# A change to a kernel

A Trainium2 kernel in raw Bass for eight cores. Each change is traced through the code before it is run; then its result is given, and at the end why.

## The inputs

From the reference program:

~~~python
kernel_name = 'mk_seq_postln_d1_jaxref_1024_5d4c30'
~~~

The reference program's inputs, by name, type and shape, before any split over the cores:

~~~text
L0_attn_hidden_states: float32 [16, 2048, 1024]
L0_attn_ln1_g: float32 [1024]
L0_attn_ln1_b: float32 [1024]
L0_attn_wq: float32 [1024, 1024]
L0_attn_bq: float32 [1024]
L0_attn_wk: float32 [1024, 1024]
L0_attn_bk: float32 [1024]
L0_attn_wv: float32 [1024, 1024]
L0_attn_bv: float32 [1024]
L0_attn_wproj: float32 [1024, 1024]
L0_attn_bproj: float32 [1024]
L0_attn_ln2_g: float32 [1024]
L0_attn_ln2_b: float32 [1024]
L0_attn_w1: float32 [1024, 4096]
L0_attn_b1: float32 [4096]
L0_attn_w2: float32 [4096, 1024]
L0_attn_b2: float32 [1024]
L0_ffn_router_w: float32 [8, 1024]
L0_ffn_Wg: float32 [8, 2816, 1024]
L0_ffn_Wu: float32 [8, 2816, 1024]
L0_ffn_Wd: float32 [8, 1024, 2816]
~~~

## The kernel

This version passes the check below. Parts that the changes do not touch are left out, as marked.

~~~python
import numpy as np
import ml_dtypes
from contextlib import ExitStack
import concourse.bass as bass
import concourse.mybir as mybir
from concourse.bass_utils import run_bass_kernel_spmd
from concourse.bass import IndirectOffsetOnAxis
from concourse.alu_op_type import AluOpType as ALU
F32 = mybir.dt.float32
BF16 = mybir.dt.bfloat16
I32 = mybir.dt.int32
U32 = mybir.dt.uint32
AF = mybir.ActivationFunctionType
AX = mybir.AxisListType
HID = 1024
HD = 64
EPS = 1e-5
E_EXP = 8
I_MOE = 2816
I_FFN = 4096
KB = 1024
TB = 128
SKIP = float(1 << 22)
NW1, NW2 = 4, 2
NWC = NW1 + NW2
def windows_for(S):
    return [(max(0, i - 128), min(S, i + 384)) for i in range(0, S, 256)]
def alpha_table(S):
    wins = windows_for(S)
    nw = len(wins)
    al = np.arange(256, dtype=np.float64) / 255.0
    row = np.zeros(512 * nw, dtype=np.float64)
    for w, (start, end) in enumerate(wins):
        L = end - start
        ov = 0 if w == 0 else 256
# ... lines 36 to 43 left out
    row = np.concatenate([row[0:1024], row[512 * (nw - 1):]])
    out = np.broadcast_to(row.astype(np.float32), (128, 1536))
    return np.ascontiguousarray(out.astype(ml_dtypes.bfloat16))
def build_program(S=2048, NSEQ=2):
    nc = bass.Bass("TRN2", target_bir_lowering=False)
    NT = S // 128
    NFB = NSEQ * S // 512
    wins = windows_for(S)
    NW = len(wins)
    NTOK = NSEQ * S
    NTA = NTOK // 128
    NBLK = 2 * NTOK // TB + E_EXP - 1
    INFO_ROWS = E_EXP * NTOK + NBLK * TB
# ... lines 57 to 62 left out
    wq = din("wq", [HID, HID], F32)
# ... lines 64 to 73 left out
    d_alpha = din("c_alpha", [128, 1536], BF16)
    d_sel = din("c_sel", [128, 32 * 128], BF16)
# ... lines 76 to 93 left out
    info_hbm = nc.dram_tensor("info_hbm", [INFO_ROWS, 4], I32, kind="Internal").ap()
# ... lines 95 to 98 left out
    with ctx:
        base = (nc.sbuf_base + 31) // 32 * 32
        def place(name, shape, dtype, offset):
            return nc.alloc_sbuf_tensor_at(name, list(shape), dtype, offset=base + offset)
        def sem(name):
            return ctx.enter_context(nc.semaphore(name))
        PB = 200 * KB
        ident = place("ident", [128, 128], BF16, PB)
        ones = place("ones", [128, 128], BF16, PB + 256)
# ... lines 108 to 111 left out
        spot = {"at": PB + 960}
        def small(name, width, dtype):
            at = spot["at"]
            spot["at"] = at + (width * (2 if dtype is BF16 else 4) + 31) // 32 * 32
            return place(name, [128, width], dtype, at)
        c_ln1 = small("c_ln1", 16, F32)
        mx = small("mx", 48, F32)
        nm = [small(f"nm{b}", 128, BF16) for b in range(2)]
# ... lines 120 to 141 left out
        rowi = [small(f"rowi{b}", 8, I32) for b in range(2)]
        info_o = [small(f"info_o{b}", 32, I32) for b in range(2)]
        info_g = [small(f"info_g{b}", 4, I32) for b in range(4)]
# ... lines 145 to 158 left out
        same = small("same", 72, F32)
        wbs = small("wbs", 72, F32)
        wbd = small("wbd", 72, F32)
        vidx = small("vidx", 72, I32)
        W1 = 32 * KB
        xnT = place("xnT", [128, 8 * S], BF16, 0)
# ... lines 165 to 184 stand in the diff
        c_bproj = place("bproj", [128, HID], F32, W1 + 20 * KB)
        c_b2c = place("b2c", [128, HID], F32, W1 + 24 * KB)
        c_pb2 = place("pb2", [128, HID], F32, W1 + 28 * KB)
        xbA = [place(f"xbA{b}", [128, HID], F32, W1 + 32 * KB + b * 4 * KB) for b in range(2)]
        w1s = place("w1s", [128, 8 * I_FFN], BF16, 0)
        w2s = place("w2s", [128, 32 * HID], BF16, 64 * KB)
        h1T = place("h1T", [128, 32 * 512], BF16, 128 * KB)
        xn2T = place("xn2T", [128, 8 * 512], BF16, 160 * KB)
        xn2 = [place(f"xn2{b}", [128, HID], BF16, 168 * KB + b * 2 * KB) for b in range(2)]
        o_in = [place(f"o_in{b}", [128, HID], BF16, 172 * KB + b * 2 * KB) for b in range(4)]
        rt = [place(f"rt{b}", [128, HID], F32, 180 * KB + b * 4 * KB) for b in range(3)]
        x1b = [place(f"x1b{b}", [128, HID], BF16, 192 * KB + b * 2 * KB) for b in range(2)]
        x1T = [place(f"x1T{b}", [128, HID], BF16, 196 * KB + b * 2 * KB) for b in range(2)]
        wup = [place(f"wup{c}", [128, 11264], BF16, c * 22 * KB) for c in range(NW1)]
        wdn = [place(f"wdn{c}", [128, 11264], BF16, (88 + c * 22) * KB) for c in range(NW2)]
        xgt = [place(f"xgt{b}", [128, HID], BF16, 132 * KB + b * 2 * KB) for b in range(2)]
        xgT = [place(f"xgT{b}", [128, HID], BF16, 136 * KB + b * 2 * KB) for b in range(2)]
# ... lines 202 to 204 left out
        rg = [place(f"rg{b}", [128, HID], F32, 156 * KB + b * 4 * KB) for b in range(2)]
        outb = [place(f"outb{b}", [128, HID], F32, 164 * KB + b * 4 * KB) for b in range(2)]
        widx = place("widx", [128, NBLK * NWC], I32, 172 * KB)
# ... lines 208 to 210 left out
        pp = [ctx.enter_context(nc.psum_tensor(f"pp{i}", [128, 1024], F32)) for i in range(4)]
        psb = [pp[i // 2][:, 512 * (i % 2):512 * (i % 2) + 512] for i in range(8)]
        pbT = psb[7].bitcast(BF16)
        pbX = [psb[6].bitcast(BF16), pbT]
        pbL = psb[3].bitcast(BF16)
# ... lines 216 to 221 left out
        s_bv = sem("bv_in")
# ... lines 223 to 227 left out
        s_e0 = sem("ln1_transpose_out")
        s_w = [sem(f"w_in{b}") for b in range(2)]
        s_qkmm = sem("qkv_mm")
        s_qkev = sem("qk_out")
        s_vev = sem("v_out")
        s_mxm = sem("row_scores_mm")
        s_mxr = sem("row_max")
        s_nm = sem("row_max_tile")
        s_mtr = sem("row_max_transposed")
        s_mte = sem("row_max_out")
        s_ac = sem("att_const_in")
# ... lines 239 to 245 stand in the diff
        s_xu = [sem(f"xu_in{b}") for b in range(2)]
        s_pmm = sem("proj_mm")
        s_pev = sem("proj_out")
        s_pst = [sem(f"proj_stored{b}") for b in range(2)]
        s_w1 = [sem(f"w1_in{c}") for c in range(8)]
# ... lines 251 to 298 left out
        def stage_end(eng, who):
            n = stages["n"].get(who, 0) + 1
            stages["n"][who] = n
            eng.drain().then_inc(s_stage, 1)
            eng.wait_ge(s_stage, 5 * n)
# ... lines 304 to 316 stand in the diff
                                 (c_b1, d_b1), (c_tri, d_tri), (c_iota, d_iota), (c_ln2, d_ln2), (c_ln1, d_ln1)):
                    sp.dma_start(out=dst[:], in_=src).then_inc(s_const, 16)
            for tt in range(NT):
                n = s * NT + tt
# ... lines 321 to 331 stand in the diff
                b = n % 2
                v.wait_ge(*x_in(n))
                for h in range(2):
                    v.bn_stats(bst1[:, 6 * h:6 * h + 6], x0t[n % 3][:, 512 * h:512 * h + 512])
                v.drain()
                v.bn_aggr(mv1[b][:], bst1[:])
                v.drain()
                v.tensor_scalar(var1[b][:], mv1[b][:, 1:2], EPS, None, ALU.add).then_inc(s_var1, 1)
            def norm(tt):
                n = s * NT + tt
                b = n % 2
                v.wait_ge(s_rs1, n + 1)
                if n >= 2:
                    v.wait_ge(s_t0, n - 1)
                v.tensor_scalar(xn1[b][:], x0t[n % 3][:], mv1[b][:, 0:1], rs1[b][:],
                                ALU.subtract, ALU.mult).then_inc(s_xn1, 1)
# ... lines 348 to 354 stand in the diff
                    return
                for part in range(0 if j else 1, 3 if j < NKV - 1 else 2):
# ... lines 357 to 383 stand in the diff
                for b in range(2):
                    v.memset(nm[b][:], 0.0)
            stats(0)
            for tt in range(4):
# ... lines 388 to 394 stand in the diff
                    stats(4 * tb + 4 + i // 4)
                if tb < 3 and i % 4 == 2:
# ... lines 397 to 406 stand in the diff
                n = s * NT + tt
                a.wait_ge(s_t0, n + 1)
                for kk in range(8):
                    lo = S * kk + 128 * tt
                    i = a.activation(xnT[:, lo:lo + 128], pbL[:, 128 * kk:128 * kk + 128], AF.Identity,
                                     bias=c_ln1[:, 8 + kk:9 + kk], scale=c_ln1[:, kk:kk + 1])
                i.then_inc(s_e0, 1)
            def row_max_out(t):
                n = s * NT + t
                a.wait_ge(s_mtr, n + 1)
                a.activation(mT[:, 128 * t:128 * t + 128], pbL[:, 0:128], AF.Copy).then_inc(s_mte, 1)
            if s == 0:
                a.wait_ge(s_zero, 1)
                a.dma_start(out=info_hbm.rearrange("(p n) f -> p (n f)", p=128), in_=skipt[:]).then_inc(s_zst, 16)
# ... lines 421 to 423 left out
            for G in range(96):
                tb, i = G // 16, G % 16
                if G < 64:
                    dst, bias = (qT, c_bq) if i < 8 else (kT, c_bk)
                    j = i % 8
# ... lines 429 to 492 stand in the diff
            if s == 0:
                t.wait_ge(s_const, 16 * 9)
            for tt in range(4):
                ln1_rows(tt)
            for G in range(96):
                tb, i, pk = G // 16, G % 16, G % 3
                if i == 0 and tb < 4:
                    t.wait_ge(s_e0, s * NT + 4 * tb + 4)
                if G == 0:
                    t.wait_ge(s_w[0], 16 * (2 * s + 1))
                if G == 8:
                    t.wait_ge(s_w[1], 16 * (s + 1))
                if G == 64:
                    t.wait_ge(s_w[0], 16 * (2 * s + 2))
                if G >= 67:
# ... lines 508 to 516 stand in the diff
                        m = t.matmul(psb[pk], wb[:, 1024 * kk + 128 * j:1024 * kk + 128 * j + 128],
                                     xnT[:, S * kk + 512 * tb:S * kk + 512 * tb + 512],
                                     start=(kk == 0), stop=(kk == 7))
                    else:
                        tt, ob = (G - 64) // 2, G % 2
                        m = t.matmul(psb[pk], xnT[:, S * kk + 128 * tt:S * kk + 128 * tt + 128],
                                     wbuf[0][:, 1024 * kk + 512 * ob:1024 * kk + 512 * ob + 512],
# ... lines 524 to 537 stand in the diff
        tiles_to = np.concatenate([[0], np.cumsum([ktiles[w] for w, hp in units])]).astype(int).tolist()
        NS = tiles_to[-1]
        def sp_att(sp, s):
            pass
        w_up2, wub2, w_dn2, wdb2 = (w.rearrange("r (a c) -> (r a) c", c=512).rearrange("(q a) c -> q (a c)", a=4)
                                    for w in (w_up, wub_hbm, w_dn, wdb_hbm))
        NCU, NCD = E_EXP * NW1 * 11 // 2, E_EXP * NW2 * 11 // 2
        w12 = [(w1b_hbm.rearrange("r (a c) -> (r a) c", c=2048), w1.rearrange("r (a c) -> (r a) c", c=2048)),
# ... lines 546 to 553 stand in the diff
                g.wait_ge(s_cv[i % 4], 16 * (i // 4))
            if i < NCF:
                (dst, src), r = w12[i // 16], 128 * (i % 16)
            elif i < NCF + NCU:
                dst, src, r = wub2, w_up2, 128 * (i - NCF)
            else:
                dst, src, r = wdb2, w_dn2, 128 * (i - NCF - NCU)
            g.dma_start(out=dst[r:r + 128, :], in_=src[r:r + 128, :]).then_inc(s_cv[i % 4], 16)
        def pool_att(g, s):
            g.dma_start(out=wbufP[:].rearrange("p (kk o) -> p kk o", kk=8),
# ... lines 564 to 575 stand in the diff
                    k = 128 * (16 * (w % 2) + 2 * hp + r)
                    t.matmul(dst[:, 512 * r:512 * r + L], c_sel[64 * r:64 * r + 64, k:k + 128],
                             mT[64 * r:64 * r + 64, start:end], start=True, stop=False)
                for r in range(2):
# ... lines 580 to 585 stand in the diff
                L, n = end - start, s * NU + u
                if kt == 0 and n >= 2:
# ... lines 588 to 613 stand in the diff
                n = s * NU + u
                b = n % 2
                if step == 0:
# ... lines 617 to 624 stand in the diff
            for u, (w, hp) in enumerate(units):
                L, n = wins[w][1] - wins[w][0], s * NU + u
                for kt in range(ktiles[w]):
                    m = s * NS + tiles_to[u] + kt
                    if kt == 0 and n >= 2:
                        a.wait_ge(s_av, n - 1)
                    a.wait_ge(s_sc, m + 1)
                    a.activation(ex[n % 2][kt][:].rearrange("p (r q) -> p r q", r=2)[:, :, 0:L],
                                 pp[m % 2][:].rearrange("p (r q) -> p r q", r=2)[:, :, 0:L], AF.Exp,
# ... lines 634 to 645 stand in the diff
                v.wait_ge(s_wr, n + 1)
# ... lines 647 to 662 stand in the diff
            for tt in range(NT):
                b, n = tt % 2, s * NT + tt
                sp.wait_ge(s_pev, 2 * n + 2)
                sp.dma_start(out=base_hbm[128 * n:128 * n + 128, :], in_=base_t[b][:]).then_inc(s_pst[b], 16)
                sp.dma_start(out=o_hbm[128 * n:128 * n + 128, :], in_=o_bf[b][:]).then_inc(s_pst[b], 16)
            for b in range(2):
                sp.wait_ge(s_pst[b], 32 * (s + 1) * NT // 2)
        def act_proj(a, s):
            for tt in range(NT):
                if tt >= 2:
                    a.wait_ge(s_pev, s * 2 * NT + 2 * (tt - 1))
                a.dma_start(out=x0t2[tt % 2][:], in_=x[s, 128 * tt:128 * tt + 128, :]).then_inc(s_xu[tt % 2], 16)
        def dve_proj(v, s):
            v.wait_ge(s_pc, 32 * (s + 1))
            v.tensor_add(c_pb2[:], c_bproj[:], c_b2c[:])
# ... lines 678 to 685 stand in the diff
                    pk = (g + 1) % 2
                    lo, hi = 512 * ob, 512 * ob + 512
                    v.wait_ge(s_pmm, s * 2 * NT + g + 1)
                    if ob == 0 and s * NT + tt >= 2:
                        v.wait_ge(s_pst[b], 32 * (s * NT // 2 + tt // 2))
# ... lines 691 to 696 stand in the diff
                tt, ob, pk = g // 2, g % 2, (g + 1) % 2
                if g >= 2:
                    t.wait_ge(s_pev, s * 2 * NT + g - 1)
                for kk in range(8):
                    i = t.matmul(psb[pk][:], ctxT[:, S * kk + 128 * tt:S * kk + 128 * tt + 128],
                                 wbufP[:, 1024 * kk + 512 * ob:1024 * kk + 512 * ob + 512],
                                 start=(kk == 0), stop=(kk == 7))
                i.then_inc(s_pmm, 1)
        def sp_ffn(sp):
            def o_rows(k):
                for ti in range(4):
                    n = 4 * k + ti
                    if k:
                        sp.wait_ge(s_xn, n - 3)
                    sp.dma_start(out=o_in[ti][:], in_=o_hbm[128 * n:128 * n + 128, :]).then_inc(s_oin[ti], 16)
            def base_rows(n):
                if n >= 3:
                    sp.wait_ge(s_rst[n % 3], 16 * (n // 3))
                    sp.wait_ge(s_x1b, n - 2)
                sp.dma_start(out=rt[n % 3][:], in_=base_hbm[128 * n:128 * n + 128, :]).then_inc(s_bs[n % 3], 16)
# ... lines 717 to 719 left out
            for k in range(NFB):
                if k + 1 < NFB:
                    o_rows(k + 1)
                for ti in range(4):
                    n = 4 * k + ti
                    sp.wait_ge(s_x1, n + 1)
                    sp.dma_start(out=r_hbm[128 * n:128 * n + 128, :], in_=rt[n % 3][:]).then_inc(s_rst[n % 3], 16)
                    sp.wait_ge(s_x1b, n + 1)
                    sp.dma_start(out=xb_hbm[128 * n:128 * n + 128, :], in_=x1b[n % 2][:]).then_inc(s_xst[n % 2], 16)
                    if n + 3 < NTA:
                        base_rows(n + 3)
            for b in range(3):
                sp.wait_ge(s_rst[b], 16 * ((NTA + 2 - b) // 3))
            for b in range(2):
                sp.wait_ge(s_xst[b], 16 * NTA // 2)
        def act_ffn(a):
# ... lines 736 to 744 left out
            for k in range(NFB):
                for ii in range(32):
                    a.wait_ge(s_f1, 32 * k + ii + 1)
                    a.activation(h1T[:, 512 * ii:512 * ii + 512], psb[(40 * k + ii) % 4][:], AF.Gelu,
# ... lines 749 to 755 left out
        pbY = psb[6][:].bitcast(BF16)
        def pe_ffn(t):
            def ln2_rows(n):
# ... lines 759 to 761 left out
                for j in range(8):
                    i = t.transpose(pbT[:, 128 * j:128 * j + 128], xn2[n % 2][:, 128 * j:128 * j + 128], ident[:])
# ... lines 764 to 779 left out
            def rank(k):
# ... lines 781 to 784 left out
                t.matmul(psb[4][:, 32:64], ones[:], maskb[:], start=True, stop=True).then_inc(s_rk, 1)
# ... lines 786 to 829 left out
        def dve_ffn(v):
            def stats2(k):
# ... lines 832 to 839 left out
                v.tensor_scalar(var2[:], mv2[:].rearrange("p (t f) -> p t f", f=2)[:, :, 1], EPS, None,
                                ALU.add).then_inc(s_var2, 1)
            def norm2(n):
# ... lines 843 to 846 left out
                v.tensor_scalar(xn2[n % 2][:], o_in[ti][:], mv2[:, 2 * ti:2 * ti + 1], rs2[:, ti:ti + 1],
                                ALU.subtract, ALU.mult).then_inc(s_xn, 1)
# ... lines 849 to 855 left out
            def ffn_out(k, gi):
# ... lines 857 to 861 left out
                v.tensor_tensor(ap, psb[(40 * k + 32 + gi) % 4][:], ap, ALU.add).then_inc(s_f2ev, 1)
                v.drain()
                v.bn_stats(bst[:, 6 * h:6 * h + 6], ap)
            def ln3(n):
# ... lines 866 to 869 left out
                v.tensor_scalar(var_e[b][:], mv[b][:, 1:2], EPS, None, ALU.add).then_inc(s_var3, 1)
                v.wait_ge(s_rs3, n + 1)
                v.tensor_scalar(rt[n % 3][:], rt[n % 3][:], mv[b][:, 0:1], rst[b][:],
                                ALU.subtract, ALU.mult).then_inc(s_x1, 1)
# ... lines 874 to 882 left out
            def route(k):
# ... lines 884 to 889 left out
                v.tensor_copy(lg4[:], psb[5][:, 0:32]).then_inc(s_lgc, 1)
# ... lines 891 to 908 left out
                v.tensor_tensor(maskb[:].rearrange("p (t e) -> p t e", t=4), ohv[:, :, 0, :], ohv[:, :, 1, :],
                                ALU.add).then_inc(s_rmk, 1)
# ... lines 911 to 923 left out
                for ti in range(4):
                    dst = bases[:, 8 * ti + 8:8 * ti + 16] if ti < 3 else base8[:]
# ... lines 926 to 1048 left out
        def pool_moe(g, bc_info, bc_wu, bc_wd, bc_tok):
# ... lines 1050 to 1053 left out
            def down_in(b, c):
                at = NWC * b + NW1 + c
# ... lines 1056 to 1121 left out
        def pe_moe(t):
# ... lines 1123 to 1140 left out
            for b in range(NBLK):
                xT = xgT[b % 2]
                t.wait_ge(s_te, 7 * b if b else 1)
                for c in range(NG):
# ... lines 1145 to 1147 left out
                    for kk in range(8):
                        piece, at = (8 * c + kk) // NU8, (8 * c + kk) % NU8
# ... lines 1150 to 1175 left out
        def act_moe(a):
            def x_rows(b):
                m = 7 * b - 1 if b else 0
                a.wait_ge(s_xtr, b + 1)
                a.activation(xgT[b % 2][:], pbX[m % 2], AF.Copy).then_inc(s_te, 1)
            def h_rows(b, j):
# ... lines 1182 to 1184 left out
                a.activation(hT[:, 512 * j:512 * j + w], pbX[m % 2][:, 0:w], AF.Copy).then_inc(s_te, 1)
# ... lines 1186 to 1201 left out
        def dve_moe(v):
            def finish(b):
                v.wait_ge(s_rstd, b + 1)
                if b >= 2:
                    v.wait_ge(s_ysc[b % 2], 16 * (b // 2))
                v.tensor_scalar(outb[b % 2][:], rg[b % 2][:], mv[b % 2][:, 0:1], rst[b % 2][:],
                                ALU.subtract, ALU.mult).then_inc(s_ob, 1)
            for b in range(NBLK):
                for j in range(6):
                    if j == 2 and b:
                        finish(b - 1)
                    n = 6 * b + j
                    w = 512 if j < 5 else 256
                    ups = psb[(NG * b + 2 * j + 1) % 4][:, 0:512] if j < 5 else psb[(NG * b + 10) % 4][:, 256:512]
                    v.wait_ge(s_silu, n + 1)
                    v.wait_ge(s_p1, NG * b + min(2 * j + 2, NG))
                    v.tensor_tensor(h_tm[:, 512 * j:512 * j + w], silu_t[n % 2][:, 0:w], ups,
                                    ALU.mult).then_inc(s_h, 1)
                v.wait_ge(s_rg[b % 2], 16 * (b // 2 + 1))
                for half in range(2):
                    ap = rg[b % 2][:, 512 * half:512 * half + 512]
                    v.wait_ge(s_dn, 2 * b + half + 1)
                    v.scalar_tensor_tensor(ap, psb[4 + half][:], info_g[b % 4][:, 3:4].bitcast(F32), ap,
                                           ALU.mult, ALU.add).then_inc(s_dev, 1)
# ... lines 1226 to 1230 left out
                v.tensor_scalar(var_e[b % 2][:], mv[b % 2][:, 1:2], EPS, None, ALU.add).then_inc(s_var, 1)
            finish(NBLK - 1)
        block = ctx.enter_context(nc.Block())
        @block.tensor
        def pe_program(t):
            with nc.allow_low_precision(reason="bf16 operands per problem tolerance"):
                for s in range(NSEQ):
# ... lines 1238 to 1247 left out
        def act_program(a):
            with nc.allow_low_precision(reason="bf16 operands per problem tolerance"):
                for s in range(NSEQ):
# ... lines 1251 to 1260 left out
        def dve_program(v):
            with nc.allow_low_precision(reason="bf16 operands per problem tolerance"):
                for s in range(NSEQ):
# ... lines 1264 to 1274 left out
        def pool_program(g):
            bc_info = g.to_reg(INFO_ROWS - 1)
            bc_wu = g.to_reg(E_EXP * NW1 * 128 - 1)
            bc_wd = g.to_reg(E_EXP * NW2 * 128 - 1)
            bc_tok = g.to_reg(NTOK - 1)
            for s in range(NSEQ):
                pool_qkv(g, s)
# ... lines 1282 to 1287 stand in the diff
            pool_moe(g, bc_info, bc_wu, bc_wd, bc_tok)
        @block.sync
        def sp_program(sp):
            for s in range(NSEQ):
                sp_qkv(sp, s)
                stage_end(sp, "sp")
                sp_att(sp, s)
                stage_end(sp, "sp")
                sp_proj(sp, s)
                stage_end(sp, "sp")
            sp_ffn(sp)
            stage_end(sp, "sp")
# ... lines 1300 to 1306 left out
def iota_table(ntok):
# ... lines 1308 to 1314 left out
    t[:, 152:216] = np.tril(np.ones((8, 8), np.float32)).reshape(1, 64)
# ... lines 1316 to 1333 left out
def _prep_inputs(kw, shard_x, w_up, w_dn):
    bf = ml_dtypes.bfloat16
    rep = lambda a: np.ascontiguousarray(
        np.broadcast_to(np.asarray(a, np.float32), (128, a.shape[-1])))
    S = shard_x.shape[1]
    m = {
        "x": np.ascontiguousarray(shard_x, dtype=np.float32),
        "wq": np.ascontiguousarray(kw["L0_attn_wq"], np.float32),
# ... lines 1342 to 1350 left out
        "c_ones": np.ones((128, 128), dtype=np.float32).astype(bf),
        "c_alpha": alpha_table(S),
        "c_sel": sel_table(),
# ... lines 1354 to 1357 left out
        "c_bv": rep(kw["L0_attn_bv"]),
# ... lines 1359 to 1370 left out
def kernel(**kw):
    x_full = np.asarray(kw["L0_attn_hidden_states"], np.float32)
    B, S, _ = x_full.shape
# ... lines 1374 to 1380 left out
~~~

## The check

Each version is built for the chip and then run in the instruction-level simulator with its race detector on. The run must end, and the outputs must be finite and agree with the reference within bounds. A version can fail by a data race, a semaphore race, a deadlock, NaN or inf, wrong values, a read of memory that it has not written, or a refusal by the build. The simulator fills memory that was never written with NaN and refuses most reads of bytes that still belong to an earlier tile.

## Change 1, to the kernel above

~~~diff
--- before.py
+++ after.py
@@ -165,20 +165,20 @@
         ctxT = place("ctx", [128, 8 * S], BF16, 0)
         qT = place("qT", [128, 8 * S], BF16, W1)
         kT = place("kT", [128, 8 * S], BF16, W1 + 32 * KB)
-        v_aug = place("v_aug", [128, NT * 1536], BF16, 96 * KB)
-        wbuf = [place(f"wbuf{b}", [128, 8 * 1024], BF16, 144 * KB + b * 16 * KB) for b in range(2)]
-        skipt = place("skipt", [128, INFO_ROWS * 4 // 128], I32, 144 * KB)
-        x0t = [place(f"x0t{b}", [128, HID], F32, 176 * KB + b * 4 * KB) for b in range(3)]
-        xn1 = [place(f"xn1{b}", [128, HID], BF16, 188 * KB + b * 2 * KB) for b in range(2)]
-        c_bv = place("bv", [128, HID], F32, 192 * KB)
-        mT = place("mT", [128, S], BF16, 196 * KB)
-        ex = [[place(f"ex{b}{kt}", [128, 1024], BF16, (144 + 8 * b + 2 * kt) * KB) for kt in range(4)]
+        v_tm = place("v_tm", [128, NT * 1024], BF16, 96 * KB)
+        wbuf = [place(f"wbuf{b}", [128, 8 * 1024], BF16, 128 * KB + b * 16 * KB) for b in range(2)]
+        skipt = place("skipt", [128, INFO_ROWS * 4 // 128], I32, 128 * KB)
+        ex = [[place(f"ex{b}{kt}", [128, 1024], BF16, (128 + 8 * b + 2 * kt) * KB) for kt in range(4)]
               for b in range(2)]
-        c_sel = place("sel_row", [128, 32 * 128], BF16, 160 * KB)
-        c_alpha = place("alpha", [128, 1536], BF16, 168 * KB)
-        tmp256 = [place(f"tmp{b}", [128, 256], BF16, 171 * KB + b * 512) for b in range(2)]
-        rec = [place(f"rec{b}", [128, 512], F32, 172 * KB + b * 2 * KB) for b in range(2)]
-        wbufP = place("wbufP", [128, 8 * 1024], BF16, 176 * KB)
+        wbufP = place("wbufP", [128, 8 * 1024], BF16, 144 * KB)
+        x0t = [place(f"x0t{b}", [128, HID], F32, 160 * KB + b * 4 * KB) for b in range(3)]
+        xn1 = [place(f"xn1{b}", [128, HID], BF16, 172 * KB + b * 2 * KB) for b in range(2)]
+        c_bv = place("bv", [128, HID], F32, 176 * KB)
+        mT = place("mT", [128, S], BF16, 180 * KB)
+        c_sel = place("sel_row", [128, 32 * 128], BF16, 184 * KB)
+        c_alpha = place("alpha", [128, 1536], BF16, 192 * KB)
+        tmp256 = [place(f"tmp{b}", [128, 256], BF16, 195 * KB + b * 512) for b in range(2)]
+        rec = [place(f"rec{b}", [128, 512], F32, 196 * KB + b * 2 * KB) for b in range(2)]
         base_t = [place(f"base{b}", [128, HID], F32, W1 + b * 4 * KB) for b in range(2)]
         o_bf = [place(f"obf{b}", [128, HID], BF16, W1 + 8 * KB + b * 2 * KB) for b in range(2)]
         x0t2 = [place(f"x0u{b}", [128, HID], F32, W1 + 12 * KB + b * 4 * KB) for b in range(2)]
@@ -239,7 +239,10 @@
         s_sc = sem("score_mm")
         s_ex = sem("exp_out")
         s_av = sem("value_mm")
+        s_ln = sem("den_read")
         s_wr = sem("den_inverse")
+        s_xa = sem("x_plus_bproj")
+        s_rr = sem("right_scores_even")
         s_ctx = sem("ctx_read")
         s_wp = sem("wproj_in")
         s_pc = sem("proj_const_in")
@@ -304,13 +307,11 @@
         def key_block(j):
             return max(0, 256 * j - 128), min(S, 256 * j + 128)
         NKV = S // 256 + 1
-        NF = 16 * NT
+        TQ = 9
+        NPQ = 8 * TQ
+        NFS = 2 * NPQ + 24 * (NT - 1 - TQ) + 16
         def x_in(n):
             return s_x0[n % 3], 16 * (n // 3 + 1)
-        def fills(G):
-            if G < 32:
-                return (0, 0) if G < 16 else (G - 16, G - 15)
-            return min(NF, 16 + 4 * (G - 32)), min(NF, 20 + 4 * (G - 32))
         def sp_qkv(sp, s):
             if s == 0:
                 for dst, src in ((ident, d_ident), (ones, d_ones), (c_bq, d_bq), (c_bk, d_bk),
@@ -321,11 +322,24 @@
                 if n >= 3:
                     sp.wait_ge(s_xn1, n - 2)
                 sp.dma_start(out=x0t[n % 3][:], in_=x[s, 128 * tt:128 * tt + 128, :]).then_inc(s_x0[n % 3], 16)
-                if tt == 3:
+                if s == 0 and tt == 3:
                     sp.dma_start(out=c_bv[:], in_=d_bv).then_inc(s_bv, 16)
-            sp.wait_ge(s_qkmm, s * 96 + 64)
-            sp.dma_start(out=c_sel[:], in_=d_sel).then_inc(s_ac, 16)
-            sp.dma_start(out=c_alpha[:], in_=d_alpha).then_inc(s_ac, 16)
+            if s == 0:
+                sp.dma_start(out=c_sel[:], in_=d_sel).then_inc(s_ac, 16)
+                sp.dma_start(out=c_alpha[:], in_=d_alpha).then_inc(s_ac, 16)
+        def row_max_tile(v, s, t):
+            n, j = s * NT + t, (t + 1) // 2
+            parts = mx[:].rearrange("p (h b) -> p h b", b=3)
+            dst = nm[n % 2][:].rearrange("p (r a h) -> p r a h", r=2, a=4)
+            if n >= 2:
+                v.wait_ge(s_mtr, n - 1)
+            v.drain()
+            for part in range(0 if j else 1, 2 if j < NKV - 1 else 1):
+                i = v.tensor_tensor(dst[:, :, (j - 1 + part) % 2, :],
+                                    parts[:, :, part].unsqueeze(1).broadcast_to([128, 2, 16]),
+                                    parts[:, :, part + 1].unsqueeze(1).broadcast_to([128, 2, 16]), ALU.max)
+            i.then_inc(s_nm, 1)
+            v.drain()
         def dve_qkv(v, s):
             def stats(tt):
                 n = s * NT + tt
@@ -348,7 +362,7 @@
             def row_max(f):
                 t, h = f // 16, f % 16
                 j = (t + 1) // 2
-                v.wait_ge(s_mxm, s * NF + f + 1)
+                v.wait_ge(s_mxm, s * NFS + f + 1)
                 if 2 <= j <= NKV - 3:
                     v.tensor_reduce(mx[:, 3 * h:3 * h + 3], pp[2 + f % 2][:, 0:768].rearrange("p (b k) -> p b k", b=3),
                                     AX.X, ALU.max).then_inc(s_mxr, 1)
@@ -357,27 +371,11 @@
                     lo, hi = (e - (256 * j - 384) for e in key_block(j - 1 + part))
                     i = v.tensor_reduce(mx[:, 3 * h + part:3 * h + part + 1], pp[2 + f % 2][:, lo:hi], AX.X, ALU.max)
                 i.then_inc(s_mxr, 1)
-            def row_max_tile(t):
-                n, j = s * NT + t, (t + 1) // 2
-                parts = mx[:].rearrange("p (h b) -> p h b", b=3)
-                dst = nm[n % 2][:].rearrange("p (r a h) -> p r a h", r=2, a=4)
-                if n >= 2:
-                    v.wait_ge(s_mtr, n - 1)
-                v.drain()
-                for part in range(0 if j else 1, 2 if j < NKV - 1 else 1):
-                    i = v.tensor_tensor(dst[:, :, (j - 1 + part) % 2, :],
-                                        parts[:, :, part].unsqueeze(1).broadcast_to([128, 2, 16]),
-                                        parts[:, :, part + 1].unsqueeze(1).broadcast_to([128, 2, 16]), ALU.max)
-                i.then_inc(s_nm, 1)
-                v.drain()
             def v_out(g):
                 tt, ob = g // 2, g % 2
-                dst = v_aug[:, 1536 * tt + 768 * ob:1536 * tt + 768 * ob + 768]
                 v.wait_ge(s_qkmm, s * 96 + 64 + g + 1)
-                v.tensor_tensor(dst.rearrange("p (h a d) -> p h a d", h=4, a=3)[:, :, 0:3:2, :],
-                                psb[(64 + g) % 3].rearrange("p (h a d) -> p h a d", h=4, a=2),
-                                c_bv[:, 512 * ob:512 * ob + 512].rearrange("p (h a d) -> p h a d", h=4, a=2),
-                                ALU.add).then_inc(s_vev, 1)
+                v.tensor_tensor(v_tm[:, 1024 * tt + 512 * ob:1024 * tt + 512 * ob + 512], psb[(64 + g) % 3],
+                                c_bv[:, 512 * ob:512 * ob + 512], ALU.add).then_inc(s_vev, 1)
             if s == 0:
                 v.memset(half_neg[:], -0.5)
                 v.memset(skipt[:], int(SKIP)).then_inc(s_zero, 1)
@@ -388,7 +386,7 @@
                 if tt < 3:
                     stats(tt + 1)
                 norm(tt)
-            v.wait_ge(s_bv, 16 * (s + 1))
+            v.wait_ge(s_bv, 16)
             for G in range(96):
                 tb, i = G // 16, G % 16
                 if tb < 3 and i % 4 == 0:
@@ -397,10 +395,12 @@
                     norm(4 * tb + 4 + i // 4)
                 if G > 64:
                     v_out(G - 65)
-                for f in range(*fills(G)):
-                    row_max(f)
-                    if f % 16 == 15:
-                        row_max_tile(f // 16)
+                if G >= 24:
+                    P = G - 24
+                    row_max(2 * P)
+                    row_max(2 * P + 1)
+                    if P % 8 == 7:
+                        row_max_tile(v, s, P // 8)
             v_out(31)
         def act_qkv(a, s):
             def ln1_out(tt):
@@ -429,64 +429,58 @@
                     a.wait_ge(s_qkmm, s * 96 + G + 1)
                     a.activation(dst[:, S * j + 512 * tb:S * j + 512 * tb + 512], psb[G % 3], AF.Identity,
                                  bias=bias[:, j:j + 1]).then_inc(s_qkev, 1)
+                if G >= 35 and G % 8 == 3:
+                    row_max_out((G - 35) // 8)
                 if tb < 3 and i % 4 == 3:
                     ln1_out(4 * tb + 4 + i // 4)
-                if G >= 34 and G % 4 == 2 and (G - 34) // 4 < NT - 1:
-                    row_max_out((G - 34) // 4)
-            row_max_out(NT - 1)
+            row_max_out(TQ - 1)
         def pool_qkv(g, s):
+            def w_in(b, src):
+                g.dma_start(out=wbuf[b][:].rearrange("p (kk o) -> p kk o", kk=8),
+                            in_=src.rearrange("(kk p) o -> p kk o", p=128)).then_inc(s_w[b], 16)
             if s == 0:
                 g.dma_start(out=c_rt[:].rearrange("p (kk e) -> p kk e", kk=8),
                             in_=router_t.rearrange("(kk p) e -> p kk e", p=128)).then_inc(s_rt, 16)
                 g.wait_ge(s_zst, 16)
-            def w_in(b, src):
-                g.dma_start(out=wbuf[b][:].rearrange("p (kk o) -> p kk o", kk=8),
-                            in_=src.rearrange("(kk p) o -> p kk o", p=128)).then_inc(s_w[b], 16)
-            w_in(0, wq)
+            if s == 0:
+                w_in(0, wq)
             w_in(1, wk)
-            c = s * (NCQ + NCA)
             for tt in range(NT):
                 n = s * NT + tt
                 g.wait_ge(s_var1, n + 1)
                 g.tensor_tensor(rs1[n % 2][:], var1[n % 2][:], half_neg[:, 0:1], ALU.pow).then_inc(s_rs1, 1)
-                if s == 0 and tt == 3:
-                    g.memset(v_aug[:].rearrange("p (h a d) -> p h a d", a=3, d=64)[:, :, 1, :], 1.0)
-                if tt >= 4:
-                    for i in range(3):
-                        convert(g, c + 3 * (tt - 4) + i)
             g.wait_ge(s_qkmm, s * 96 + 56)
             w_in(0, wv)
-            for i in range(3 * (NT - 4), NCQ):
-                convert(g, c + i)
+            for i in range(NCQ):
+                convert(g, s * (NCQ + NCA) + i)
         def pe_qkv(t, s):
             def ln1_rows(tt):
                 n = s * NT + tt
                 t.wait_ge(s_xn1, n + 1)
                 if n:
                     t.wait_ge(s_e0, n)
-                if s * NT + max(0, tt - 11):
-                    t.wait_ge(s_mte, s * NT + max(0, tt - 11))
+                if tt >= 12:
+                    t.wait_ge(s_mte, s * NT + (tt - 10) // 2)
                 for j in range(8):
                     i = t.transpose(pbL[:, 128 * j:128 * j + 128], xn1[n % 2][:, 128 * j:128 * j + 128], ident[:])
                 i.then_inc(s_t0, 1)
-            def row_scores(f):
-                tt, h = f // 16, f % 16
-                j, r, c0, dst = (tt + 1) // 2, 64 * (h % 2), S * (h // 2), pp[2 + f % 2]
-                n = s * NF + f
-                if n >= 2:
-                    t.wait_ge(s_mxr, n - 1)
+            def row_scores(P):
+                tt, c0 = P // 8, S * (P % 8)
+                j, n = (tt + 1) // 2, s * NFS + 2 * P
+                if P:
+                    t.wait_ge(s_mxr, n)
                 first, at = max(0, 256 * j - 384), 256 * j - 384
-                mid, last = min(S, 256 * j + 128), min(S, 256 * j + 384)
-                i = t.matmul(dst[:, first - at:mid - at], qT[r:r + 64, c0 + 128 * tt:c0 + 128 * tt + 128],
+                mid, last = 256 * j + 128, 256 * j + 384
+                for r in (0, 64):
+                    t.matmul(pp[2 + r // 64][:, first - at:512], qT[r:r + 64, c0 + 128 * tt:c0 + 128 * tt + 128],
                              kT[r:r + 64, c0 + first:c0 + mid], start=True, stop=True)
-                if j < NKV - 1:
-                    i = t.matmul(dst[:, 512:512 + last - mid], qT[r:r + 64, c0 + 128 * tt:c0 + 128 * tt + 128],
-                                 kT[r:r + 64, c0 + mid:c0 + last], start=True, stop=True)
-                i.then_inc(s_mxm, 1)
+                for r in (0, 64):
+                    t.matmul(pp[2 + r // 64][:, 512:768], qT[r:r + 64, c0 + 128 * tt:c0 + 128 * tt + 128],
+                             kT[r:r + 64, c0 + mid:c0 + last], start=True, stop=True).then_inc(s_mxm, 1)
             def row_max_rows(tt):
                 n = s * NT + tt
                 t.wait_ge(s_nm, n + 1)
-                t.wait_ge(s_e0, s * NT + min(NT, tt + 12))
+                t.wait_ge(s_e0, s * NT + min(NT, 2 * tt + 12))
                 if n:
                     t.wait_ge(s_mte, n)
                 t.transpose(pbL[:, 0:128], nm[n % 2][:], ident[:]).then_inc(s_mtr, 1)
@@ -508,9 +502,8 @@
                     t.wait_ge(s_vev, s * 32 + G - 66)
                 elif G >= 3:
                     t.wait_ge(s_qkev, s * 64 + G - 2)
-                f, fend = fills(G)
-                if f < fend and G % 16 == 0:
-                    t.wait_ge(s_qkev, s * 64 + min(64, G))
+                if G in (24, 32, 64):
+                    t.wait_ge(s_qkev, s * 64 + G // 24 * 16)
                 for kk in range(8):
                     if G < 64:
                         wb, j = wbuf[i // 8], i % 8
@@ -524,14 +517,13 @@
                                      start=(kk == 0), stop=(kk == 7))
                     if kk == 7:
                         m.then_inc(s_qkmm, 1)
-                    if kk % 2 and f < fend:
-                        if f >= 16 and f % 16 == 8:
-                            row_max_rows(f // 16 - 1)
-                        row_scores(f)
-                        f += 1
+                    if kk == 3 and G >= 24:
+                        if G >= 35 and G % 8 == 3:
+                            row_max_rows((G - 35) // 8)
+                        row_scores(G - 24)
                 if tb < 3 and i % 4 == 3:
                     ln1_rows(4 * tb + 4 + i // 4)
-            row_max_rows(NT - 1)
+            row_max_rows(TQ - 1)
         units = [(w, hp) for w in range(NW) for hp in range(8)]
         NU = len(units)
         ktiles = [(end - start) // 128 for start, end in wins]
@@ -546,8 +538,8 @@
                (w2b_hbm.rearrange("(q a) c -> q (a c)", a=2), w2.rearrange("(q a) c -> q (a c)", a=2))]
         NCF = 32
         NCV = NCF + NCU + NCD
-        NCF3 = 3
-        NCQ = 46
+        NCF3 = 4
+        NCQ = 24
         NCA = (NCV - NCF3 * NTA) // NSEQ - NCQ
         def convert(g, i):
             if i >= 4:
@@ -564,12 +556,56 @@
                         in_=wproj.rearrange("(kk p) o -> p kk o", p=128)).then_inc(s_wp, 16)
             for i in range(NCA):
                 convert(g, s * (NCQ + NCA) + NCQ + i)
+        NSL = 25 * (NT - 1 - TQ) + 17
+        def first_slot(u):
+            return min(NSL, 3 * u if u < 8 else 4 * u - 8 if u < 24 else 3 * u + 16)
+        def slot(u, kt):
+            i = first_slot(u) + kt
+            if i >= first_slot(u + 1):
+                return None
+            t = min(NT - 1, TQ + i // 25)
+            k = i - 25 * (t - TQ)
+            if k == (24 if t < NT - 1 else 16):
+                return t, 8, 0
+            return (t, k // 3, k % 3) if t < NT - 1 else (t, k // 2, k % 2)
+        def slot_fills(t, hp, step):
+            return 2 * NPQ + 24 * (t - TQ) + (3 if t < NT - 1 else 2) * hp + step
+        pbF = psb[7]
         def pe_att(t, s):
+            def row_slot(tt, hp, step):
+                n = s * NT + tt
+                if hp == 8:
+                    t.wait_ge(s_nm, n + 1)
+                    t.transpose(pbF.bitcast(BF16)[:, 0:128], nm[n % 2][:], ident[:]).then_inc(s_mtr, 1)
+                    return
+                j, c0 = (tt + 1) // 2, S * hp
+                at, mid = 256 * j - 384, min(S, 256 * j + 128)
+                if step < 2:
+                    r = 64 * step
+                    t.wait_ge(s_mxr, s * NFS + slot_fills(tt, hp, step))
+                    if hp == 0 and step == 0:
+                        t.wait_ge(s_mte, n)
+                    t.matmul(pbF[:, 0:mid - at], qT[r:r + 64, c0 + 128 * tt:c0 + 128 * tt + 128],
+                             kT[r:r + 64, c0 + at:c0 + mid], start=True, stop=True).then_inc(s_mxm, 1)
+                else:
+                    t.wait_ge(s_rr, 8 * (s * (NT - 1 - TQ) + tt - TQ) + hp + 1)
+                    right(tt, hp, 64).then_inc(s_mxm, 1)
+            def right(tt, hp, r):
+                j, c0 = (tt + 1) // 2, S * hp
+                mid, last = 256 * j + 128, min(S, 256 * j + 384)
+                return t.matmul(pbF[:, 4 * r:4 * r + last - mid], qT[r:r + 64, c0 + 128 * tt:c0 + 128 * tt + 128],
+                                kT[r:r + 64, c0 + mid:c0 + last], start=True, stop=True)
+            def right_even(tt, hp):
+                t.wait_ge(s_mxr, s * NFS + slot_fills(tt, hp, 2))
+                right(tt, hp, 0).then_inc(s_rr, 1)
             def scores(u, kt):
                 w, hp = units[u]
                 start, end = wins[w]
                 L, c0, n = end - start, S * hp + start, s * NS + tiles_to[u] + kt
                 dst = pp[n % 2]
+                row = slot(u, kt)
+                if row and row[1] < 8 and row[2] == 2:
+                    right_even(row[0], row[1])
                 if n >= 2:
                     t.wait_ge(s_ex, n - 1)
                 for r in range(2):
@@ -580,6 +616,8 @@
                     i = t.matmul(dst[:, 512 * r:512 * r + L], kT[64 * r:64 * r + 64, c0 + 128 * kt:c0 + 128 * kt + 128],
                                  qT[64 * r:64 * r + 64, c0:c0 + L], start=False, stop=True)
                 i.then_inc(s_sc, 1)
+                if row:
+                    row_slot(*row)
             def values(u, kt):
                 w, hp = units[u]
                 start, end = wins[w]
@@ -588,26 +626,44 @@
                     t.wait_ge(s_ctx, n - 1)
                 t.wait_ge(s_ex, s * NS + tiles_to[u] + kt + 1)
                 for r in range(2):
-                    at = 1536 * (start // 128 + kt) + 192 * hp + 64 * r
-                    i = t.matmul(pp[2 + n % 2][:, 512 * r:512 * r + L], v_aug[:, at:at + 128],
-                                 ex[n % 2][kt][:, 512 * r:512 * r + L], start=(kt == 0), stop=(kt == ktiles[w] - 1))
+                    at = 1024 * (start // 128 + kt) + 128 * hp + 64 * r
+                    t.matmul(psb[4 + n % 2][64 * r:64 * r + 64, 0:L], v_tm[:, at:at + 64],
+                             ex[n % 2][kt][:, 512 * r:512 * r + L], start=(kt == 0), stop=(kt == ktiles[w] - 1),
+                             tile_position=(0, 64 * r))
+            def sums(u, kt):
+                w, hp = units[u]
+                L, n = wins[w][1] - wins[w][0], s * NU + u
+                if kt == 0 and n:
+                    t.wait_ge(s_ln, n)
+                for r in range(2):
+                    i = t.matmul(psb[6][64 * r:64 * r + 64, 0:L], ones[:, 0:64], ex[n % 2][kt][:, 512 * r:512 * r + L],
+                                 start=(kt == 0), stop=(kt == ktiles[w] - 1), tile_position=(0, 64 * r))
                 if kt == ktiles[w] - 1:
                     i.then_inc(s_av, 1)
-            t.wait_ge(s_ac, 32 * (s + 1))
+            t.wait_ge(s_ac, 32)
             for u, (w, hp) in enumerate(units):
-                before = ktiles[units[u - 1][0]] if u else 0
+                done = ktiles[units[u - 1][0]] if u else 0
+                if hp == 0 and w >= 4:
+                    t.wait_ge(s_mte, s * NT + min(NT, 2 * w + 3))
                 scores(u, 0)
                 scores(u, 1)
-                for kt in range(min(2, before)):
+                for kt in range(min(2, done)):
                     values(u - 1, kt)
-                for kt in range(2, ktiles[w]):
-                    scores(u, kt)
-                    if kt < before:
-                        values(u - 1, kt)
-                for kt in range(ktiles[w], before):
-                    values(u - 1, kt)
+                scores(u, 2)
+                for kt in range(min(2, done)):
+                    sums(u - 1, kt)
+                if done > 2:
+                    values(u - 1, 2)
+                if ktiles[w] > 3:
+                    scores(u, 3)
+                if done > 2:
+                    sums(u - 1, 2)
+                if done > 3:
+                    values(u - 1, 3)
+                    sums(u - 1, 3)
             for kt in range(ktiles[units[-1][0]]):
                 values(NU - 1, kt)
+                sums(NU - 1, kt)
         def act_att(a, s):
             def inverse(u, step):
                 L = wins[units[u][0]][1] - wins[units[u][0]][0]
@@ -617,8 +673,7 @@
                     a.wait_ge(s_av, n + 1)
                     if n >= 2:
                         a.wait_ge(s_ctx, n - 1)
-                    a.activation(rec[b][0:64, 0:L], pp[2 + b][64:128, 0:L], AF.Ln)
-                    a.activation(rec[b][64:128, 0:L], pp[2 + b][0:64, 512:512 + L], AF.Ln)
+                    a.activation(rec[b][:, 0:L], psb[6][:, 0:L], AF.Ln).then_inc(s_ln, 1)
                 else:
                     a.drain()
                     a.activation(rec[b][:, 0:L], rec[b][:, 0:L], AF.Exp, scale=-1.0).then_inc(s_wr, 1)
@@ -634,12 +689,37 @@
                                  scale=scale).then_inc(s_ex, 1)
                     if u >= 2 and kt < 2:
                         inverse(u - 2, kt)
+                    row = slot(u, kt)
+                    if row and row[1] == 8:
+                        a.wait_ge(s_mtr, s * NT + row[0] + 1)
+                        a.activation(mT[:, 128 * row[0]:128 * row[0] + 128], pbF.bitcast(BF16)[:, 0:128],
+                                     AF.Copy).then_inc(s_mte, 1)
             for u in (NU - 2, NU - 1):
                 inverse(u, 0)
                 inverse(u, 1)
         def dve_att(v, s):
-            v.wait_ge(s_ac, 32 * (s + 1))
-            for u, (w, hp) in enumerate(units):
+            def row_max(t, hp, step):
+                if hp == 8:
+                    return
+                j = (t + 1) // 2
+                heads = mx[:].rearrange("p (h b) -> p h b", b=3)
+                v.wait_ge(s_mxm, s * NFS + slot_fills(t, hp, step) + 1)
+                if step < 2:
+                    h, w = 2 * hp + step, min(S, 256 * j + 128) - 256 * j + 128
+                    if w == 256:
+                        i = v.tensor_reduce(heads[:, h, 0:2], pbF.rearrange("p (b k) -> p b k", b=2), AX.X, ALU.max)
+                    else:
+                        v.tensor_reduce(mx[:, 3 * h:3 * h + 1], pbF[:, 0:256], AX.X, ALU.max)
+                        i = v.tensor_reduce(mx[:, 3 * h + 1:3 * h + 2], pbF[:, 256:256 + w], AX.X, ALU.max)
+                else:
+                    w = min(S, 256 * j + 384) - 256 * j - 128
+                    i = v.tensor_reduce(heads[:, 2 * hp:2 * hp + 2, 2],
+                                        pbF.rearrange("p (b k) -> p b k", b=2)[:, :, 0:w], AX.X, ALU.max)
+                i.then_inc(s_mxr, 1)
+                if hp == 7 and step == (2 if t < NT - 1 else 1):
+                    row_max_tile(v, s, t)
+            def finish(u):
+                w, hp = units[u]
                 start, end = wins[w]
                 L, ov, n = end - start, 0 if w == 0 else 256, s * NU + u
                 b, al, cc = n % 2, 512 * (0 if w == 0 else 1 if w < NW - 1 else 2), S * hp + start
@@ -647,16 +727,21 @@
                 v.tensor_tensor(rec[b][:, 0:L], rec[b][:, 0:L], c_alpha[:, al:al + L], ALU.mult)
                 v.drain()
                 if w:
-                    for r in (0, 64):
-                        v.tensor_tensor(tmp256[b][r:r + 64, :], pp[2 + b][r:r + 64, 8 * r:8 * r + 256],
-                                        rec[b][r:r + 64, 0:256], ALU.mult)
-                for r in (0, 64):
-                    i = v.tensor_tensor(ctxT[r:r + 64, cc + ov:cc + L], pp[2 + b][r:r + 64, 8 * r + ov:8 * r + L],
-                                        rec[b][r:r + 64, ov:L], ALU.mult)
-                i.then_inc(s_ctx, 1)
+                    v.tensor_tensor(tmp256[b][:], psb[4 + b][:, 0:256], rec[b][:, 0:256], ALU.mult)
+                v.tensor_tensor(ctxT[:, cc + ov:cc + L], psb[4 + b][:, ov:L], rec[b][:, ov:L],
+                                ALU.mult).then_inc(s_ctx, 1)
                 if w:
                     v.drain()
                     v.tensor_tensor(ctxT[:, cc:cc + 256], ctxT[:, cc:cc + 256], tmp256[b][:], ALU.add)
+            v.wait_ge(s_ac, 32)
+            for u, (w, hp) in enumerate(units):
+                for kt in range(ktiles[w]):
+                    if slot(u, kt):
+                        row_max(*slot(u, kt))
+                    if kt == 1 and u >= 2:
+                        finish(u - 2)
+            finish(NU - 2)
+            finish(NU - 1)
         def sp_proj(sp, s):
             sp.dma_start(out=c_bproj[:], in_=d_bproj).then_inc(s_pc, 16)
             sp.dma_start(out=c_b2c[:], in_=d_b2).then_inc(s_pc, 16)
@@ -678,8 +763,7 @@
             for tt in range(NT):
                 b = tt % 2
                 v.wait_ge(s_xu[b], 16 * (s * NT // 2 + tt // 2 + 1))
-                v.tensor_add(xbA[b][:], x0t2[b][:], c_bproj[:])
-                v.drain()
+                v.wait_ge(s_xa, s * NT + tt + 1)
                 v.scalar_tensor_tensor(x0t2[b][:], x0t2[b][:], 2.0, c_pb2[:], ALU.mult, ALU.add)
                 for ob in range(2):
                     g = 2 * tt + ob
@@ -691,6 +775,17 @@
                     v.drain()
                     v.tensor_tensor(base_t[b][:, lo:hi], psb[pk][:], x0t2[b][:, lo:hi], ALU.add)
                     v.tensor_tensor(o_bf[b][:, lo:hi], psb[pk][:], xbA[b][:, lo:hi], ALU.add).then_inc(s_pev, 1)
+        def pool_proj(g, s):
+            if s + 1 < NSEQ:
+                g.dma_start(out=wbuf[0][:].rearrange("p (kk o) -> p kk o", kk=8),
+                            in_=wq.rearrange("(kk p) o -> p kk o", p=128)).then_inc(s_w[0], 16)
+            g.wait_ge(s_pc, 32 * (s + 1))
+            for tt in range(NT):
+                b = tt % 2
+                g.wait_ge(s_xu[b], 16 * (s * NT // 2 + tt // 2 + 1))
+                if tt >= 2:
+                    g.wait_ge(s_pev, s * 2 * NT + 2 * (tt - 1))
+                g.tensor_tensor(xbA[b][:], x0t2[b][:], c_bproj[:], ALU.add).then_inc(s_xa, 1)
         def pe_proj(t, s):
             t.wait_ge(s_wp, 16 * (s + 1))
             for g in range(2 * NT):
@@ -1282,6 +1377,7 @@
                 stage_end(g, "pool")
                 pool_att(g, s)
                 stage_end(g, "pool")
+                pool_proj(g, s)
                 stage_end(g, "pool")
             pool_ffn(g, bc_info)
             stage_end(g, "pool")
~~~

### Trace

1. The hunks in order.
 - Layout: `v_aug` becomes `v_tm` at 96–128 KB. wbuf/skipt/ex move to 128 KB, wbufP to 144, x0t to 160, xn1 to 172, bv to 176, mT to 180, c_sel to 184, c_alpha to 192, tmp to 195, rec to 196.
 - Semaphores `s_ln`, `s_xa`, `s_rr` are added.
 - QKV row maxima cover tiles 0–8 only (TQ=9), in head pairs; c_bv, c_sel and c_alpha load once.
 - Pool loses the ones memset; NCQ=24, NCF3=4.
 - Attention gets row slots in `pbF = psb[7]`, values in psb[4]/psb[5], denominators in psb[6].
 - `finish` works on all 128 partitions.
 - `dve_proj` loses the xbA add and a drain; `pool_proj` does that add and prefetches wq.

2. Layout. v_tm is 16·1024·2 = 32 KB and ends at 128. wbuf ends at 160. ex ends at 128+8+6+2 = 144, below wbufP. rec ends at 200 = PB. skipt takes 41856·16/128 = 5232 bytes inside wbuf[0], and the wq load follows `g.wait_ge(s_zst, 16)`. c_sel, c_alpha and c_bv must survive until s=1; the printed projection buffers stop at 72 KB, apart from wbufP and the prefetched wbuf[0]. No overlap.

3. QKV fills. P = G−24, tile P//8. Does tile 1 at G=32 read kT columns up to 640 too early? The explicit wait gives 32//24·16 = 16, which is weak. The ordinary `s_qkev` wait gives G−2 = 30. Head pair i at G=32+i needs the key group G=24+i, count 25+i, against a wait for 30+i. Tile 5 at G=64 ends at 1152 in block 2, finished by count 48, against 62. Tile 8 needs column 1408, block 2 again. Covered.

4. QKV banks. Row halves r=0 and r=64 write pp[2] and pp[3], so row tiles never share a bank. Each `s_mxm` increment sits on the second matmul of its buffer, and the Trainium skill's TensorE page says matmuls complete in program order. On pbL (psb[3]) the order is ln1 rows 11, max 0, rows 12, rows 13, max 1, rows 14, rows 15, max 2. Waits `(tt - 10) // 2` give 1,1,2,2, and `2 * tt + 12` gives 12,14,16. These match.

5. Weight counts. `s_w[0]` reaches 16 (wq), 32 (wv), 48 (prefetch in projection 0), 64. PE waits 16, 32, 48, 64. At the prefetch, wbuf[0]'s last readers lie behind stage ends. Conversion: NCV=296, NCA=(296−128)/2−24=60; the pool_ffn lines are left out.

6. Slots. NSL = 25·6+17 = 167. first_slot gives 0,3,…,24 at u=8, 88 at u=24, 166 at u=50, 167 from u=51. Tile 10 ends at slot 49 (u=14), well before w=4 at u=32. Tile 14 ends at slot 149 (u=44), before w=6 at u=48; tile 15 at u=50, before u=56. `s_mte` waits of 2w+3 = 11,13,15,16 cover each window's end tile. NFS = 144+144+16 = 304 agrees with slot_fills.

7. pbF. Can the two right-hand matmuls, on row tiles 0 and 64, meet in bank 7? `t.wait_ge(s_rr, ...)` holds the second until the first completes; six tiles of eight give the count. Steps 0 and 1 are parted by `s_mxr`, and the bf16 transpose is guarded by `s_nm` before and `s_mte` after. Tile 14 writes 128 columns at 0 and 256, and DVE reads exactly those. Tile 15 writes 384 and reads 0:256 and 256:384.

8. Values and sums. The r halves use quadrants 0–1 and 2–3 of one bank with all 128 rows, so `start` clears only its own quadrants. sums(u,0) waits for Ln(u−1), which ACT runs at (u+1,0), after scores(u+1,0) are issued: no cycle. exp into ex[n%2] waits for `s_av`, placed on the last sums, after the last values. rec reuse waits for `s_ctx`. In DVE, `finish(u - 2)` at kt=1 comes after that slot's row_max, so PE's next `s_mxr` wait is met. The last finishes follow the loop. `finish` drains between the rec multiply and its readers, and before tmp256 is read. These hold.

9. Projection, Pool side. xbA is written after `s_xu` and, for tt≥2, after `s_pev` 2(tt−1), so the tile tt−2 readers are done. DVE overwrites x0t2 only after `s_xa`. GpSimd touches SBUF only. Sound.

10. Projection, DVE side, looking at what the deleted lines ordered. Before, the stream was `v.tensor_add(c_pb2[:], c_bproj[:], c_b2c[:])`, then for tt=0 the xbA add, then `v.drain()`, then `v.scalar_tensor_tensor(x0t2[b][:], x0t2[b][:], 2.0, c_pb2[:], ...)`. The drain covered the xbA add and also the c_pb2 write. Is another drain left between them? The tensor_add is old line 677 and the hunk starts at 678 with `for tt in range(NT):`, so no hidden line lies between. What remains is `v.wait_ge(s_xu[b], ...)` and `v.wait_ge(s_xa, s * NT + tt + 1)`.

11. Could either wait imply that c_pb2 has landed? `s_xu` comes from ACT's x load, which for tt=0 waits on nothing. `s_xa` comes from Pool, which waits for `s_pc` and `s_xu`; both can be met without any DVE progress. The tensor_add carries no increment. So the read of 1024 c_pb2 floats follows its write on one queue with neither drain nor semaphore, and no other DVE instruction lies between. The Trainium skill's VectorE page says the automatic per-op flush does not make a same-engine read-after-write safe, and a tail was measured stale. The surviving `v.drain()` in the ob loop comes after this read. The same gap appears at tt=0 in both sequences.

12. Weighing. Attention and layout changes close; no deadlock, unwritten read or semaphore mismatch is seen. The unordered c_pb2 write and read in `dve_proj` is present on every schedule and first met in sequence 0's projection. The detector should report it as a data race, even if the computed values come out right.

Verdict before the run: it fails with a data race (chance of passing: 6 in 100).

### Result

The version failed with a data race.

~~~text
RaceCondition: Single-core race (core 0)
READ(pb2_145) without proper synchronization with prior op WRITE(pb2_145) which is DVE instruction #787, but this READ is only synchronized with DVE instructions through #786.
Prior Instruction I-36023 : DVE TensorTensor out=[dt.float32@pb2_145_set:[[1024, 128], [1, 1024]]] in=[dt.float32@bproj_143_set:[[1024, 128], [1, 1024]], dt.float32@b2c_144_set:[[1024, 128], [1, 1024]]] op=AluOpType.add 
Current Instruction I-36026 : DVE TensorScalarPtr out=[dt.float32@x0u0_141_set:[[1024, 128], [1, 1024]]] in=[dt.float32@x0u0_141_set:[[1024, 128], [1, 1024]], 2, dt.float32@pb2_145_set:[[1024, 128], [1, 1024]]] op0=AluOpType.mult reverse0=False op1=AluOpType.add reverse1=False apply_transpose=False is_tensor_scalar_addr=False is_scalar_tensor_tensor=True is_tensor_tensor_scan=False negate_second_output=False 
~~~

## Trying a fix

Steps 10 and 11 of the trace already found this fault. The message's write of pb2_145, DVE instruction #787, is the `v.tensor_add` into `c_pb2`; its read into x0u0_141 is the tt=0 `v.scalar_tensor_tensor`, synchronized only through #786. A repair can supply one drain between them; before the tile loop, once per sequence, suffices.

~~~diff
--- before.py
+++ after.py
@@ -761,4 +761,5 @@
             v.wait_ge(s_pc, 32 * (s + 1))
             v.tensor_add(c_pb2[:], c_bproj[:], c_b2c[:])
+            v.drain()
             for tt in range(NT):
                 b = tt % 2
~~~

The drain completes the write of `c_pb2` before any tile reads it, in both sequences. Later DVE reads of `x0t2` still follow the drain inside the `ob` loop, and the Pool add of `xbA` is ordered by `s_xa`. The added drain changes no count and cannot deadlock. The remaining risk is a second fault hidden behind this one, in the feed-forward stage with `NCF3 = 4` or in sequence 1, whose lines are partly left out. Chance of passing: 85 in 100.

The patched version passed the check.

The run confirms that the single `v.drain()` cures the fault: no race is left on pb2 in either sequence, and none was hidden behind it in the simulator; the patched version was not run on a chip. It keeps the whole change, the move of the `xbA` add to Pool included, and puts back one drain per sequence where each tile had one. The pass does not prove each hunk alone, the left-out feed-forward lines included. A drain is not the only possible repair: a semaphore raised by the `v.tensor_add` and waited for before the read would order the pair too.

## Why change 1 failed

The deciding rule is the one from the Trainium skill's VectorE page: the automatic flush does not make a same-engine read-after-write safe. Before the change, the `v.drain()` after the `xbA` add protected this read at tt=0.

Harm on a chip is unclear. That page's stale cases are a scalar operand and a read of a tile's tail with no semaphore between; this reader walks all 1024 columns from the first, behind two waits.

The trace in hindsight. The verdict was right, and by the right cause. Step 10 decided it, by asking what else the deleted drain had ordered; step 11 held too. Step 2's "No overlap" is too wide as worded: `ex` lies over `wbuf[0]` and `wbufP` over `wbuf[1]`, and these pairs are safe because stage ends part their uses. The patched version adds only a drain, so its pass supports the simulator side of steps 2 to 9. Nothing shown says whether the simulator checks two row tiles meeting in one bank, so that part of steps 4 and 7 rests on the code alone. Step 5 rightly left the `pool_ffn` lines open.

To carry over. When an instruction and its drain are moved off a VectorE stream, list every earlier write on that stream that the drain also covered, and check that each later reader still has a drain between, or waits for a semaphore that the write, or a later compute instruction of the same stream, raises when it completes.
